# Channel-major self-attention products: paired causal products in two banks, column-tiled application, a running-sum scan for the normaliser, and a reordered output gate

A Trainium2 kernel in Tile, reviewed for correctness before it was run.

## The reference

~~~python
import numpy as np
import jax
import jax.numpy as jnp
def _softmax(x, axis=-1):
    return jax.nn.softmax(x, axis=axis)
def _gelu(x):
    return jax.nn.gelu(x, approximate=True)
def _silu(x):
    return jax.nn.silu(x)
def _sigmoid(x):
    return jax.nn.sigmoid(x)
def _layernorm(x, axis=-1, eps=1e-05):
    m = jnp.mean(x, axis=axis, keepdims=True)
    v = jnp.var(x, axis=axis, keepdims=True)
    return (x - m) / jnp.sqrt(v + eps)
def _scatter_add(tgt, idx, src, axis=0):
    return tgt.at[idx].add(src)
def _segment_sum(src, seg, n):
    return jax.ops.segment_sum(src, seg, n)
kernel_name = 'mk_decoder_preln_d1_seqx_r4_e13d2f'
def setup_inputs(seed: int=0):
    np.random.seed(seed)
    _w = jnp.asarray
    def _rec_inputs():
        import jax
        import jax.numpy as jnp
        _rk = jax.random.key(seed)
        x = 7.22e-05 + 1 * jax.random.normal(jax.random.fold_in(_rk, 1), (32, 256, 256), jnp.float32)
        _lenS = 256 - jax.random.randint(jax.random.fold_in(_rk, 7), (32,), 0, max(1, 256 // 4) + 1, jnp.int32)
        _lenS2 = 77 - jax.random.randint(jax.random.fold_in(_rk, 8), (32,), 0, max(1, 77 // 4) + 1, jnp.int32)
        _ctx_1024P = jax.random.normal(jax.random.fold_in(_rk, 11), (32, 16, 256), jnp.float32)
        _ctx_1024c = jax.random.dirichlet(jax.random.fold_in(_rk, 511), 0.3 * jnp.ones((16,), jnp.float32), (32, 77))
        _ctx_1024t = jnp.einsum('bsk,bkd->bsd', _ctx_1024c, _ctx_1024P)
        _ctx_1024t = _ctx_1024t * jax.lax.rsqrt(jnp.mean(jnp.square(_ctx_1024t)) + 1e-12) * 0.953939
        ctx_1024 = 4.13588e-05 + 0.999923 * (_ctx_1024t + 0.3 * jax.random.normal(jax.random.fold_in(_rk, 611), (32, 77, 256), jnp.float32))
        _validS = jnp.arange(256)[None, :] < _lenS[:, None]
        _validS2 = jnp.arange(77)[None, :] < _lenS2[:, None]
        _causal = jnp.tril(jnp.ones((256, 256), dtype=bool))
        mask_Bx1xSxS2_bk0 = jnp.logical_not(jnp.broadcast_to(_validS2[:, None, None, :], (32, 1, 256, 77)))
        return (x, ctx_1024, mask_Bx1xSxS2_bk0)
    x, ctx_1024, mask_Bx1xSxS2_bk0 = _rec_inputs()
    def _L0_attn_setup():
        import jax, jax.numpy as jnp
        import numpy as np
        H = 4
        M = 64
        KS = 4
        EPS = 1e-05
        BASE = 10000.0
        def _short_conv(x, w):
            B, T, D = x.shape
            xp = jnp.pad(x.transpose(0, 2, 1), ((0, 0), (0, 0), (w.shape[-1] - 1, 0)))
            y = jax.lax.conv_general_dilated(xp, w, (1,), 'VALID', dimension_numbers=('NCH', 'OIH', 'NCH'), feature_group_count=D)
            return jax.nn.silu(y).transpose(0, 2, 1)
        def _rope(q, k):
            T, hk = (q.shape[1], q.shape[-1])
            inv_freq = 1.0 / BASE ** (jnp.arange(0, hk, 2, dtype=jnp.float32) / hk)
            freqs = jnp.arange(T, dtype=jnp.float32)[:, None] * inv_freq[None, :]
            emb = jnp.concatenate([freqs, freqs], -1)
            cos = jnp.cos(emb)[None, :, None, :]
            sin = jnp.sin(emb)[None, :, None, :]
            def rot(x):
                x1, x2 = jnp.split(x, 2, -1)
                return jnp.concatenate([-x2, x1], -1)
            return (q * cos + rot(q) * sin, k * cos + rot(k) * sin)
        def _chunk_abc(q, k, v, s):
            B, T, Hn, Kd = q.shape
            scale = Kd ** (-0.5)
            to_t = lambda x: x.transpose(1, 0, 2, 3)
            q = to_t(q) * scale
            k = to_t(k)
            v = to_t(v)
            s = to_t(s)
            z = jax.lax.cumlogsumexp(s, axis=0)
            z_prev = jnp.concatenate([jnp.zeros_like(z[:1]), z[:-1]], 0)
            g = jnp.exp(z_prev - z)
            s_norm = jnp.exp(s - z)
            Mn, Vd = (s.shape[-1], v.shape[-1])
            hk0 = jnp.zeros((B, Hn, Kd, Mn), jnp.float32)
            def step1(hk, inp):
                qi, ki, si, gi = inp
                hk = hk * gi[:, :, None, :] + ki[..., None] * si[:, :, None, :]
                return (hk, jnp.einsum('bhk,bhkm->bhm', qi, hk))
            _, ok = jax.lax.scan(step1, hk0, (q, k, s_norm, g))
            qv = jax.nn.softmax(ok, -1)
            hv0 = jnp.zeros((B, Hn, Mn, Vd), jnp.float32)
            def step2(hv, inp):
                qvi, si, vi, gi = inp
                hv = hv * gi[..., None] + si[..., None] * vi[:, :, None, :]
                return (hv, jnp.einsum('bhm,bhmv->bhv', qvi, hv))
            _, ov = jax.lax.scan(step2, hv0, (qv, s_norm, v, g))
            return ov.transpose(1, 0, 2, 3)
        key = jax.random.key(seed)
        ks = jax.random.split(key, 11)
        B, T, D = (4, 512, 256)
        Kd, Vd = (128, 256)
        w = lambda k, shape: jax.random.normal(k, shape, jnp.float32) * 0.02
        return {'hidden_states': jax.random.normal(ks[0], (B, T, D), jnp.float32), 'Wq': w(ks[1], (D, Kd)), 'Wk': w(ks[2], (D, Kd)), 'Wv': w(ks[3], (D, Vd)), 'Ws': w(ks[4], (D, H * M)), 'Wg': w(ks[5], (D, Vd)), 'Wo': w(ks[6], (Vd, D)), 'qconv_w': w(ks[7], (Kd, 1, KS)), 'kconv_w': w(ks[8], (Kd, 1, KS)), 'vconv_w': w(ks[9], (Vd, 1, KS)), 'gnorm_w': jnp.ones((Vd // H,), jnp.float32)}
    _L0_attn_all = _L0_attn_setup()
    _L0_attn_in = {k: v for k, v in _L0_attn_all.items() if k in ('Wq', 'Wk', 'Wv', 'Ws', 'Wg', 'Wo', 'qconv_w', 'kconv_w', 'vconv_w', 'gnorm_w')}
    del _L0_attn_all
    def _L0_xattn_setup():
        import jax, jax.numpy as jnp
        import numpy as np
        D_MODEL = 256
        N_HEADS = 16
        D_HEAD = D_MODEL // N_HEADS
        B = 4
        S = 512
        NEG_INF = -10000000000.0
        key = jax.random.key(seed)
        ks = jax.random.split(key, 8)
        queries = jax.random.normal(ks[0], (B, S, D_MODEL), dtype=jnp.float32)
        keys = jax.random.normal(ks[1], (B, S, D_MODEL), dtype=jnp.float32)
        values = jax.random.normal(ks[2], (B, S, D_MODEL), dtype=jnp.float32)
        causal = jnp.tril(jnp.ones((S, S), dtype=bool))
        mask = jnp.broadcast_to(causal[None, None, :, :], (B, 1, S, S))
        sc = 1.0 / np.sqrt(D_MODEL)
        W_q = jax.random.normal(ks[3], (D_MODEL, D_MODEL), dtype=jnp.float32) * sc
        W_k = jax.random.normal(ks[4], (D_MODEL, D_MODEL), dtype=jnp.float32) * sc
        W_v = jax.random.normal(ks[5], (D_MODEL, D_MODEL), dtype=jnp.float32) * sc
        W_proj = jax.random.normal(ks[6], (D_MODEL, D_MODEL), dtype=jnp.float32) * sc
        b_proj = jnp.zeros((D_MODEL,), dtype=jnp.float32)
        return {'queries': queries, 'keys': keys, 'values': values, 'mask': mask, 'W_q': W_q, 'W_k': W_k, 'W_v': W_v, 'W_proj': W_proj, 'b_proj': b_proj}
    _L0_xattn_all = _L0_xattn_setup()
    _L0_xattn_in = {k: v for k, v in _L0_xattn_all.items() if k in ('W_q', 'W_k', 'W_v', 'W_proj', 'b_proj')}
    del _L0_xattn_all
    def _L0_ffn_setup():
        import jax, jax.numpy as jnp
        import numpy as np
        B, N, D, E, R, K = (4, 512, 256, 8, 64, 2)
        key = jax.random.key(seed)
        ks = jax.random.split(key, 5)
        scale = 0.02
        return {'x': jax.random.normal(ks[0], (B, N, D), dtype=jnp.float32), 'gate_w': jax.random.normal(ks[1], (D, E), dtype=jnp.float32) * scale, 'Wu': jax.random.normal(ks[2], (E, D, R), dtype=jnp.float32) * scale, 'Wv': jax.random.normal(ks[3], (E, D, R), dtype=jnp.float32) * scale, 'Wo': jax.random.normal(ks[4], (E, R, D), dtype=jnp.float32) * scale}
    _L0_ffn_all = _L0_ffn_setup()
    _L0_ffn_in = {k: v for k, v in _L0_ffn_all.items() if k in ('gate_w', 'Wu', 'Wv', 'Wo')}
    del _L0_ffn_all
    return {'x': x, 'ctx_1024': ctx_1024, 'mask_Bx1xSxS2_bk0': mask_Bx1xSxS2_bk0, 'L0_attn_Wq': _L0_attn_in['Wq'], 'L0_attn_Wk': _L0_attn_in['Wk'], 'L0_attn_Wv': _L0_attn_in['Wv'], 'L0_attn_Ws': _L0_attn_in['Ws'], 'L0_attn_Wg': _L0_attn_in['Wg'], 'L0_attn_Wo': _L0_attn_in['Wo'], 'L0_attn_qconv_w': _L0_attn_in['qconv_w'], 'L0_attn_kconv_w': _L0_attn_in['kconv_w'], 'L0_attn_vconv_w': _L0_attn_in['vconv_w'], 'L0_attn_gnorm_w': _L0_attn_in['gnorm_w'], 'L0_xattn_W_q': _L0_xattn_in['W_q'], 'L0_xattn_W_k': _L0_xattn_in['W_k'], 'L0_xattn_W_v': _L0_xattn_in['W_v'], 'L0_xattn_W_proj': _L0_xattn_in['W_proj'], 'L0_xattn_b_proj': _L0_xattn_in['b_proj'], 'L0_ffn_gate_w': _L0_ffn_in['gate_w'], 'L0_ffn_Wu': _L0_ffn_in['Wu'], 'L0_ffn_Wv': _L0_ffn_in['Wv'], 'L0_ffn_Wo': _L0_ffn_in['Wo']}
def reference(x, ctx_1024, mask_Bx1xSxS2_bk0, L0_attn_Wq, L0_attn_Wk, L0_attn_Wv, L0_attn_Ws, L0_attn_Wg, L0_attn_Wo, L0_attn_qconv_w, L0_attn_kconv_w, L0_attn_vconv_w, L0_attn_gnorm_w, L0_xattn_W_q, L0_xattn_W_k, L0_xattn_W_v, L0_xattn_W_proj, L0_xattn_b_proj, L0_ffn_gate_w, L0_ffn_Wu, L0_ffn_Wv, L0_ffn_Wo):
    import jax
    import jax.numpy as jnp
    def _L0_attn_ref(hidden_states, Wq, Wk, Wv, Ws, Wg, Wo, qconv_w, kconv_w, vconv_w, gnorm_w):
        import jax, jax.numpy as jnp
        import numpy as np
        H = 4
        M = 64
        KS = 4
        EPS = 1e-05
        BASE = 10000.0
        def _short_conv(x, w):
            B, T, D = x.shape
            xp = jnp.pad(x.transpose(0, 2, 1), ((0, 0), (0, 0), (w.shape[-1] - 1, 0)))
            y = jax.lax.conv_general_dilated(xp, w, (1,), 'VALID', dimension_numbers=('NCH', 'OIH', 'NCH'), feature_group_count=D)
            return jax.nn.silu(y).transpose(0, 2, 1)
        def _rope(q, k):
            T, hk = (q.shape[1], q.shape[-1])
            inv_freq = 1.0 / BASE ** (jnp.arange(0, hk, 2, dtype=jnp.float32) / hk)
            freqs = jnp.arange(T, dtype=jnp.float32)[:, None] * inv_freq[None, :]
            emb = jnp.concatenate([freqs, freqs], -1)
            cos = jnp.cos(emb)[None, :, None, :]
            sin = jnp.sin(emb)[None, :, None, :]
            def rot(x):
                x1, x2 = jnp.split(x, 2, -1)
                return jnp.concatenate([-x2, x1], -1)
            return (q * cos + rot(q) * sin, k * cos + rot(k) * sin)
        def _chunk_abc(q, k, v, s):
            B, T, Hn, Kd = q.shape
            scale = Kd ** (-0.5)
            to_t = lambda x: x.transpose(1, 0, 2, 3)
            q = to_t(q) * scale
            k = to_t(k)
            v = to_t(v)
            s = to_t(s)
            z = jax.lax.cumlogsumexp(s, axis=0)
            z_prev = jnp.concatenate([jnp.zeros_like(z[:1]), z[:-1]], 0)
            g = jnp.exp(z_prev - z)
            s_norm = jnp.exp(s - z)
            Mn, Vd = (s.shape[-1], v.shape[-1])
            hk0 = jnp.zeros((B, Hn, Kd, Mn), jnp.float32)
            def step1(hk, inp):
                qi, ki, si, gi = inp
                hk = hk * gi[:, :, None, :] + ki[..., None] * si[:, :, None, :]
                return (hk, jnp.einsum('bhk,bhkm->bhm', qi, hk))
            _, ok = jax.lax.scan(step1, hk0, (q, k, s_norm, g))
            qv = jax.nn.softmax(ok, -1)
            hv0 = jnp.zeros((B, Hn, Mn, Vd), jnp.float32)
            def step2(hv, inp):
                qvi, si, vi, gi = inp
                hv = hv * gi[..., None] + si[..., None] * vi[:, :, None, :]
                return (hv, jnp.einsum('bhm,bhmv->bhv', qvi, hv))
            _, ov = jax.lax.scan(step2, hv0, (qv, s_norm, v, g))
            return ov.transpose(1, 0, 2, 3)
        B, T, D = hidden_states.shape
        q = _short_conv(hidden_states @ Wq, qconv_w)
        k = _short_conv(hidden_states @ Wk, kconv_w)
        v = _short_conv(hidden_states @ Wv, vconv_w)
        hk = q.shape[-1] // H
        hv = v.shape[-1] // H
        q = q.reshape(B, T, H, hk)
        k = k.reshape(B, T, H, hk)
        v = v.reshape(B, T, H, hv)
        q, k = _rope(q, k)
        s = jnp.clip((hidden_states @ Ws).reshape(B, T, H, M), -32.0, 32.0)
        o = _chunk_abc(q, k, v, s)
        g = (hidden_states @ Wg).reshape(B, T, H, hv)
        var = jnp.mean(o * o, -1, keepdims=True)
        o = o * jax.lax.rsqrt(var + EPS) * gnorm_w
        o = o * jax.nn.silu(g)
        return o.reshape(B, T, H * hv) @ Wo
    def _L0_xattn_ref(queries, keys, values, mask, W_q, W_k, W_v, W_proj, b_proj):
        import jax, jax.numpy as jnp
        import numpy as np
        D_MODEL = 256
        N_HEADS = 16
        D_HEAD = D_MODEL // N_HEADS
        B = 4
        S = 512
        NEG_INF = -10000000000.0
        b, sq, _ = queries.shape
        Q = (queries @ W_q.T).reshape(b, sq, N_HEADS, D_HEAD).transpose(0, 2, 1, 3)
        K = (keys @ W_k.T).reshape(b, -1, N_HEADS, D_HEAD).transpose(0, 2, 1, 3)
        V = (values @ W_v.T).reshape(b, -1, N_HEADS, D_HEAD).transpose(0, 2, 1, 3)
        scale = jnp.sqrt(jnp.float32(D_HEAD))
        scores = jnp.einsum('bhqd,bhkd->bhqk', Q, K) / scale
        scores = jnp.where(mask, scores, NEG_INF)
        attention = jax.nn.softmax(scores, axis=-1)
        heads_out = jnp.einsum('bhqk,bhkd->bhqd', attention, V)
        heads_out = heads_out.transpose(0, 2, 1, 3).reshape(b, sq, D_MODEL)
        out = heads_out @ W_proj.T + b_proj
        return out
    def _L0_ffn_ref(x, gate_w, Wu, Wv, Wo):
        import jax, jax.numpy as jnp
        import numpy as np
        B, N, D, E, R, K = (4, 512, 256, 8, 64, 2)
        logits = jnp.einsum('bnd,de->bne', x, gate_w)
        topv, topi = jax.lax.top_k(logits, K)
        w = jax.nn.softmax(topv, axis=-1)
        u = jnp.einsum('bnd,edr->bner', x, Wu)
        v = jnp.einsum('bnd,edr->bner', x, Wv)
        s = jax.nn.silu(u) * v
        Y = jnp.einsum('bner,erd->bned', s, Wo)
        y_sel = jnp.take_along_axis(Y, topi[..., None], axis=2)
        out = jnp.einsum('bnkd,bnk->bnd', y_sel, w)
        return out
    x = x + _L0_attn_ref(_layernorm(x, axis=-1), L0_attn_Wq, L0_attn_Wk, L0_attn_Wv, L0_attn_Ws, L0_attn_Wg, L0_attn_Wo, L0_attn_qconv_w, L0_attn_kconv_w, L0_attn_vconv_w, L0_attn_gnorm_w)
    x = x + _L0_xattn_ref(_layernorm(x, axis=-1), ctx_1024, ctx_1024, mask_Bx1xSxS2_bk0, L0_xattn_W_q, L0_xattn_W_k, L0_xattn_W_v, L0_xattn_W_proj, L0_xattn_b_proj)
    x = x + _L0_ffn_ref(_layernorm(x, axis=-1), L0_ffn_gate_w, L0_ffn_Wu, L0_ffn_Wv, L0_ffn_Wo)
    return x
_drawn_inputs = setup_inputs
def setup_inputs(seed=0):
    import zlib
    import numpy as np
    out = dict(_drawn_inputs(seed))
    spreads = {'L0_attn_gnorm_w': (1.0, 0.6), 'L0_xattn_b_proj': (0.0, 0.1)}
    factors = {'L0_attn_Wq': 8.0,
     'L0_attn_Wk': 8.0,
     'L0_attn_Wv': 4.95,
     'L0_attn_Ws': 8.0,
     'L0_attn_Wg': 5.068,
     'L0_attn_Wo': 4.921,
     'L0_attn_qconv_w': 8.0,
     'L0_attn_kconv_w': 8.0,
     'L0_attn_vconv_w': 4.746,
     'L0_ffn_gate_w': 8.0,
     'L0_ffn_Wu': 8.0,
     'L0_ffn_Wv': 8.0,
     'L0_ffn_Wo': 8.0}
    for name, (base, spread) in spreads.items():
        noise = np.random.default_rng([zlib.crc32(name.encode()), seed]).standard_normal(out[name].shape)
        drawn = base * np.exp(spread * noise) if base else spread * noise
        out[name] = jnp.asarray(drawn.astype(out[name].dtype))
    for name, factor in factors.items():
        out[name] = (out[name] * factor).astype(out[name].dtype)
    return out
~~~

## The kernel before

This version passed the check below.

~~~python
from contextlib import ExitStack
import concourse.bass as bass
import concourse.tile as tile
from concourse import mybir
from concourse.bass import ts
from concourse._compat import with_exitstack
F32 = mybir.dt.float32
U8 = mybir.dt.uint8
AF = mybir.ActivationFunctionType
ALU = mybir.AluOpType
AX = mybir.AxisListType
PSUM = bass.MemoryType.PSUM
P = 128
G = 2
EPS = 1e-5
NEG = -1e10
H, HK, HV, M = 4, 32, 64, 64
ROPE_BASE = 10000.0
XH, XD = 16, 16
NE, R = 8, 64
C_ID = 0
C_MASK = C_ID + P
C_ROT = C_MASK + 3 * P
C_COS = C_ROT + P
C_SIN = C_COS + 256
C_BLK = C_SIN + 256
C_REV = C_BLK + 8
C_SEL = C_REV + NE
C_END = C_SEL + 4 * P
@with_exitstack
def decoder_layer(
    ctx: ExitStack,
    tc: tile.TileContext,
    x,
    ctxT,
    mask,
    wq,
    wk,
    wv,
    ws,
    wg,
    wo,
    qconv,
    kconv,
    vconv,
    gnorm,
    xwqT,
    xwkT,
    xwvT,
    xwpT,
    bproj,
    gate_w,
    ewu,
    ewv,
    ewo,
    consts,
    out,
):
    nc = tc.nc
    B, T, D = x.shape
    S2 = ctxT.shape[2]
    ND = D // P
    NTT = T // P
    J = G * NTT
    NTOK = G * T
    NG = B // G
    assert (T, D, J) == (256, 256, 4) and B % G == 0
    const = ctx.enter_context(tc.tile_pool(name="const", bufs=1))
    io = ctx.enter_context(tc.tile_pool(name="io", bufs=2))
    wk1 = ctx.enter_context(tc.tile_pool(name="work", bufs=2))
    small = ctx.enter_context(tc.tile_pool(name="small", bufs=4))
    ps1 = ctx.enter_context(tc.tile_pool(name="ps1", bufs=4, space=PSUM))
    ps2 = ctx.enter_context(tc.tile_pool(name="ps2", bufs=2, space=PSUM))
    def bank(name):
        return ps1.tile([P, 512], F32, tag="bank", name=name)
    def bank2(name):
        return ps2.tile([P, 2, 512], F32, tag="bank2", name=name)
    def work(shape, tag, bufs=None):
        return wk1.tile(shape, F32, tag=tag, name=tag, bufs=bufs)
    def load(g):
        xs = io.tile([P, J, D], F32, tag="xs", name="xs", bufs=4)
        nc.sync.dma_start(
            out=xs, in_=x[G * g : G * g + G].rearrange("b (t p) d -> p (b t) d", p=P)
        )
        cx = io.tile([P, ND, G, S2], F32, tag="cx", name="cx", bufs=3)
        mk = io.tile([P, J, S2], U8, tag="mk", name="mk", bufs=3)
        for b in range(G):
            nc.sync.dma_start(
                out=cx[:, :, b, :],
                in_=ctxT[G * g + b].rearrange("(c p) k -> p c k", p=P),
            )
            nc.sync.dma_start(
                out=mk[:, NTT * b : NTT * (b + 1), :],
                in_=mask[G * g + b, 0].rearrange("(t p) k -> p t k", p=P),
            )
        return xs, cx, mk
    loaded = load(0)
    cst = const.tile([P, C_END], F32, name="cst")
    nc.sync.dma_start(out=cst, in_=consts)
    ident = cst[:, C_ID : C_ID + P]
    cmask = cst[:, C_MASK : C_MASK + 3 * P]
    tri = cst[:, C_MASK : C_MASK + P]
    ones = cst[:, C_MASK + P : C_MASK + 2 * P]
    rot = cst[:, C_ROT : C_ROT + P]
    cos = cst[:, C_COS : C_COS + T]
    sin = cst[:, C_SIN : C_SIN + T]
    blk = cst[:, C_BLK : C_BLK + 8]
    rev = cst[:, C_REV : C_REV + NE]
    sel = cst[:NE, C_SEL : C_SEL + 4 * P]
    def weight(w, name):
        t = const.tile([P, w.shape[0] // P, w.shape[1]], F32, name=name)
        nc.sync.dma_start(out=t, in_=w.rearrange("(c p) n -> p c n", p=P))
        return t
    wq_s, wk_s, wv_s = weight(wq, "wq_s"), weight(wk, "wk_s"), weight(wv, "wv_s")
    ws_s, wg_s, wo_s = weight(ws, "ws_s"), weight(wg, "wg_s"), weight(wo, "wo_s")
    conv = const.tile([P, 4, 4], F32, name="conv")
    nc.sync.dma_start(out=conv[:, 0, :], in_=qconv.rearrange("p o k -> p (o k)"))
    nc.sync.dma_start(out=conv[:, 1, :], in_=kconv.rearrange("p o k -> p (o k)"))
    nc.sync.dma_start(
        out=conv[:, 2:4, :], in_=vconv.rearrange("(c p) o k -> p c (o k)", p=P)
    )
    gn = const.tile([P, 1], F32, name="gn")
    for i in range(P // HV):
        nc.sync.dma_start(
            out=gn[i * HV : (i + 1) * HV, :], in_=gnorm.rearrange("(v o) -> v o", o=1)
        )
    xq_s, xk_s = weight(xwqT, "xq_s"), weight(xwkT, "xk_s")
    xv_s, xp_s = weight(xwvT, "xv_s"), weight(xwpT, "xp_s")
    bp = const.tile([P, D], F32, name="bp")
    nc.sync.dma_start(
        out=bp, in_=bproj.rearrange("(o d) -> o d", o=1).to_broadcast([P, D])
    )
    gate_s = weight(gate_w, "gate_s")
    eu_s = const.tile([P, ND, NE, R], F32, name="eu_s")
    ev_s = const.tile([P, ND, NE, R], F32, name="ev_s")
    for c in range(ND):
        nc.sync.dma_start(out=eu_s[:, c], in_=ewu[:, ts(c, P), :].rearrange("e p r -> p e r"))
        nc.sync.dma_start(out=ev_s[:, c], in_=ewv[:, ts(c, P), :].rearrange("e p r -> p e r"))
    NEC = NE * R // P
    eo_s = const.tile([P, NEC, D], F32, name="eo_s")
    nc.sync.dma_start(
        out=eo_s, in_=ewo.rearrange("e r d -> (e r) d").rearrange("(c p) d -> p c d", p=P)
    )
    mhalf = const.tile([P, J * H], F32, name="mhalf")
    nc.vector.memset(mhalf, -0.5)
    nc.vector.tensor_scalar(wo_s, wo_s, gn, 0.5, ALU.mult, ALU.mult)
    def together(parts):
        live = [[0.0, i, n, part] for i, (part, n) in enumerate(parts)]
        while live:
            first = min(live)
            try:
                next(first[3])
            except StopIteration:
                live.remove(first)
                continue
            first[0] += 1.0 / first[2]
            yield
    def rsqrt(var, n, scale):
        t = small.tile([P, n], F32, tag=f"rs_t{n}", name="rs_t")
        nc.vector.tensor_scalar(t, var, scale, EPS, ALU.mult, ALU.add)
        r = small.tile([P, n], F32, tag=f"rs_r{n}", name="rs_r")
        nc.gpsimd.tensor_tensor(r, t, mhalf[:, :n], ALU.pow)
        return r
    def layernorm_T(xs, hT):
        st = small.tile([P, J, 6], F32, tag="ln_st", name="ln_st")
        mv = small.tile([P, J, 2], F32, tag="ln_mv", name="ln_mv")
        for j in range(J):
            nc.vector.bn_stats(st[:, j, :], xs[:, j, :])
            nc.vector.bn_aggr(mv[:, j, :], st[:, j, :])
        rstd = rsqrt(mv[:, :, 1], J, 1.0)
        yield
        for b in range(G):
            h = work([P, NTT, D], "ln_h")
            for t in range(NTT):
                j = NTT * b + t
                nc.vector.tensor_scalar(
                    h[:, t, :], xs[:, j, :], mv[:, j, 0:1], rstd[:, j : j + 1],
                    ALU.subtract, ALU.mult,
                )
            transpose_pair(h, hT[:, :, b * T : (b + 1) * T], "hT_ps")
            yield
    def project_T(hT, w, c, ps):
        for d in range(ND):
            nc.tensor.matmul(
                ps, lhsT=w[:, d, ts(c, P)], rhs=hT[:, d, :],
                start=(d == 0), stop=(d == ND - 1),
            )
    def project(hT, w, tiles, ps):
        n = w.shape[1]
        for i, j in enumerate(tiles):
            for d in range(n):
                nc.tensor.matmul(
                    ps[:, i, :], lhsT=hT[:, d, ts(j, P)], rhs=w[:, d, :],
                    start=(d == 0), stop=(d == n - 1),
                )
    def grid(ps, n):
        return ps.rearrange("p (t n) -> p t n", n=n)
    def causal_product(lhs, rhs, rows, b, dst):
        ps = bank("cp_ps")
        nc.tensor.matmul(
            ps[:, : 2 * P], lhsT=lhs[rows, b * T : b * T + P], rhs=rhs[rows, :],
            start=True, stop=True,
        )
        nc.tensor.matmul(
            ps[:, 2 * P : 3 * P], lhsT=lhs[rows, b * T + P : b * T + T], rhs=rhs[rows, P:T],
            start=True, stop=True,
        )
        nc.vector.tensor_tensor(dst, ps[:, : 3 * P], cmask, ALU.mult)
    def causal_apply(a, v, b, ps):
        for h in range(H):
            cols = slice(h * M, (h + 1) * M)
            nc.tensor.matmul(
                ps[:, 0, cols], lhsT=a[:, h, :P], rhs=v[:, 2 * b, cols], start=True, stop=True
            )
            nc.tensor.matmul(
                ps[:, 1, cols], lhsT=a[:, h, P : 2 * P], rhs=v[:, 2 * b, cols],
                start=True, stop=False,
            )
            nc.tensor.matmul(
                ps[:, 1, cols], lhsT=a[:, h, 2 * P :], rhs=v[:, 2 * b + 1, cols],
                start=False, stop=True,
            )
    def transpose_pair(src, dst, tag):
        ps = bank(tag)
        pv = grid(ps, 2 * P)
        for c in range(ND):
            for t in range(2):
                nc.tensor.transpose(pv[:, c, ts(t, P)], src[:, t, ts(c, P)], ident)
        nc.scalar.copy(dst, pv)
    def self_attention(xs):
        hT = work([P, ND, NTOK], "hT_a", 1)
        yield from layernorm_T(xs, hT)
        def conv_silu2(w, c, k, tag, bufs=1):
            ps = bank("pr_ps")
            project_T(hT, w, c, ps)
            px = grid(ps, T)
            y = work([P, G, T], "cv", 3)
            nc.scalar.activation(y, px, AF.Copy, scale=conv[:, k, 3:4])
            for s in range(1, 4):
                nc.vector.scalar_tensor_tensor(
                    y[:, :, s:], px[:, :, : T - s], conv[:, k, 3 - s : 4 - s], y[:, :, s:],
                    ALU.mult, ALU.add,
                )
            th = work([P, G, T], "cv", 3)
            nc.scalar.activation(th, y, AF.Tanh, scale=0.5)
            y2 = work([P, G, T], tag, bufs)
            nc.vector.scalar_tensor_tensor(y2, th, 1.0, y, ALU.add, ALU.mult)
            return y2
        def rope(y2, tag):
            ps = bank("rt_ps")
            nc.tensor.matmul(
                ps, lhsT=rot, rhs=y2.rearrange("p b t -> p (b t)"), start=True, stop=True
            )
            t1 = work([P, G, T], "rp", 2)
            nc.gpsimd.tensor_tensor(
                t1, y2, cos.unsqueeze(1).to_broadcast([P, G, T]), ALU.mult
            )
            t2 = work([P, G, T], "rp", 2)
            nc.vector.tensor_tensor(
                t2, grid(ps, T), sin.unsqueeze(1).to_broadcast([P, G, T]), ALU.mult
            )
            r = work([P, G, T], tag, 1)
            nc.gpsimd.tensor_tensor(r, t1, t2, ALU.add)
            return r.rearrange("p b t -> p (b t)")
        q2 = conv_silu2(wq_s, 0, 0, "cv_qk", 2)
        yield
        k2 = conv_silu2(wk_s, 0, 1, "cv_qk", 2)
        yield
        v2 = []
        for c in range(ND):
            y2 = conv_silu2(wv_s, c, 2 + c, f"cv_v{c}")
            v2.append(y2.rearrange("p b t -> p (b t)"))
            yield
        qT = rope(q2, "qT")
        yield
        kT = rope(k2, "kT")
        yield
        v = work([P, J, D], "v", 1)
        E = work([P, J, D], "E", 1)
        for b in range(G):
            ps = bank("v_ps")
            pv = grid(ps, D)
            for t in range(NTT):
                for c in range(ND):
                    nc.tensor.transpose(
                        pv[:, t, ts(c, P)], v2[c][:, ts(NTT * b + t, P)], ident
                    )
            nc.scalar.activation(v[:, NTT * b : NTT * (b + 1), :], pv, AF.Copy, scale=0.5)
            yield
            ps = bank("s_ps")
            pv = grid(ps, D)
            project(hT, ws_s, range(NTT * b, NTT * (b + 1)), pv)
            Eb = E[:, NTT * b : NTT * (b + 1), :]
            nc.vector.tensor_scalar(Eb, pv, -32.0, 32.0, ALU.max, ALU.min)
            nc.scalar.activation(Eb, Eb, AF.Exp)
            yield
        ET = work([P, ND, NTOK], "ET", 1)
        for c in range(ND):
            ps = bank("ET_ps")
            for j in range(J):
                nc.tensor.transpose(ps[:, ts(j, P)], E[:, j, ts(c, P)], ident)
            nc.scalar.copy(ET[:, c, :], ps)
            yield
        def sequence(b):
            A = work([P, H, 3 * P], "cp", 3)
            for h in range(H):
                causal_product(
                    kT, qT[:, b * T : (b + 1) * T], slice(h * HK, (h + 1) * HK), b, A[:, h, :]
                )
                yield
            ps = bank("Z_ps")
            pz = grid(ps, D)
            nc.tensor.matmul(pz[:, 0, :], lhsT=tri, rhs=E[:, 2 * b, :], start=True, stop=True)
            nc.tensor.matmul(pz[:, 1, :], lhsT=ones, rhs=E[:, 2 * b, :], start=True, stop=False)
            nc.tensor.matmul(
                pz[:, 1, :], lhsT=tri, rhs=E[:, 2 * b + 1, :], start=False, stop=True
            )
            Rz = work([P, NTT, D], "Rz")
            nc.vector.reciprocal(Rz, pz)
            yield
            ps = bank("ok_ps")
            po = grid(ps, D)
            causal_apply(A, E, b, po)
            ok = work([P, NTT * H, M], "ok")
            okf = ok.rearrange("p a m -> p (a m)")
            nc.vector.tensor_tensor(okf, ps, Rz.rearrange("p t n -> p (t n)"), ALU.mult)
            mx = small.tile([P, NTT * H], F32, tag="ok_mx", name="ok_mx")
            nc.vector.tensor_reduce(mx, ok, AX.X, ALU.max)
            nc.gpsimd.tensor_tensor(
                ok, ok, mx.unsqueeze(2).to_broadcast([P, NTT * H, M]), ALU.subtract
            )
            nc.scalar.activation(ok, ok, AF.Exp, scale=0.25 * HK**-0.5)
            sm = small.tile([P, NTT * H], F32, tag="ok_sm", name="ok_sm")
            nc.vector.tensor_reduce(sm, ok, AX.X, ALU.add)
            rs = small.tile([P, NTT * H], F32, tag="ok_rs", name="ok_rs")
            nc.vector.reciprocal(rs, sm)
            yield
            nc.gpsimd.tensor_tensor(okf, okf, Rz.rearrange("p t n -> p (t n)"), ALU.mult)
            WT = work([P, ND, T], "WT")
            transpose_pair(okf.rearrange("p (t n) -> p t n", t=NTT), WT, "WT_ps")
            yield
            PT = work([P, H, 3 * P], "cp", 3)
            for h in range(H):
                causal_product(
                    ET[:, h // 2, :], WT[:, h // 2, :],
                    slice((h % 2) * M, (h % 2) * M + M), b, PT[:, h, :],
                )
                yield
            ps = bank("ov_ps")
            causal_apply(PT, v, b, grid(ps, D))
            o = work([P, NTT * H, HV], "o")
            nc.vector.tensor_tensor(
                o, grid(ps, HV), rs.unsqueeze(2).to_broadcast([P, NTT * H, HV]), ALU.mult
            )
            yield
            sq = work([P, NTT * H, HV], "rp", 2)
            nc.gpsimd.tensor_tensor(sq, o, o, ALU.mult)
            ss = small.tile([P, NTT * H], F32, tag="o_ss", name="o_ss")
            nc.vector.tensor_reduce(ss, sq, AX.X, ALU.add)
            rstd = rsqrt(ss, NTT * H, 1.0 / HV)
            ps = bank("g_ps")
            project(hT, wg_s, range(NTT * b, NTT * (b + 1)), grid(ps, D))
            th = work([P, NTT * H, HV], "g_th")
            nc.scalar.activation(th, grid(ps, HV), AF.Tanh, scale=0.5)
            nc.vector.scalar_tensor_tensor(th, th, 1.0, grid(ps, HV), ALU.add, ALU.mult)
            nc.gpsimd.tensor_tensor(o, o, th, ALU.mult)
            nc.gpsimd.tensor_tensor(
                o, o, rstd.unsqueeze(2).to_broadcast([P, NTT * H, HV]), ALU.mult
            )
            yield
            oT = work([P, ND, T], "oT")
            transpose_pair(o.rearrange("p (t h) v -> p t (h v)", t=NTT), oT, "oT_ps")
            yield
            ps = bank("wo_ps")
            po = grid(ps, D)
            project(oT, wo_s, range(NTT), po)
            js = slice(NTT * b, NTT * (b + 1))
            nc.vector.tensor_tensor(xs[:, js, :], po, xs[:, js, :], ALU.add)
            yield
        yield from together([(sequence(b), 1) for b in range(G)])
    def cross_attention(xs, cx, mk):
        hT = work([P, ND, NTOK], "hT_x", 1)
        yield from layernorm_T(xs, hT)
        QT = work([P, ND, NTOK], "QT", 1)
        Kb = work([P, G, ND, 8, S2], "Kb", 1)
        for c in range(ND):
            ps = bank("Q_ps")
            project_T(hT, xq_s, c, ps)
            nc.scalar.copy(QT[:, c, :], ps)
            ps = bank("K_ps")
            for d in range(ND):
                nc.tensor.matmul(
                    ps[:, : G * S2], lhsT=xk_s[:, d, ts(c, P)],
                    rhs=cx[:, d].rearrange("p b k -> p (b k)"),
                    start=(d == 0), stop=(d == ND - 1),
                )
            for b in range(G):
                nc.vector.tensor_tensor(
                    Kb[:, b, c],
                    ps[:, ts(b, S2)].unsqueeze(1).to_broadcast([P, 8, S2]),
                    blk.unsqueeze(2).to_broadcast([P, 8, S2]),
                    ALU.mult,
                )
            yield
        V = work([S2, G, XH, XD + 1], "V", 1)
        nc.gpsimd.memset(V[:, :, :, XD : XD + 1], 1.0)
        ps = bank("V_ps")
        pv = grid(ps, D)
        for b in range(G):
            for d in range(ND):
                nc.tensor.matmul(
                    pv[:S2, b, :], lhsT=cx[:, d, b, :], rhs=xv_s[:, d, :],
                    start=(d == 0), stop=(d == ND - 1),
                )
        for b in range(G):
            nc.scalar.copy(
                V[:, b, :, :XD], pv[:S2, b, :].rearrange("k (h d) -> k h d", d=XD)
            )
        sc = float(XD) ** 0.5
        cap = work([P, J, S2], "cap", 1)
        nc.vector.tensor_scalar(cap, mk, 3e38, NEG * sc, ALU.mult, ALU.add)
        nc.gpsimd.tensor_tensor(xs, xs, bp.unsqueeze(1).to_broadcast([P, J, D]), ALU.add)
        yield
        def weights(j):
            b = j // NTT
            s = work([P, XH, S2], "s")
            for c in range(ND):
                ps = bank2("sc_ps")
                for q in range(2):
                    nc.tensor.matmul(
                        ps[:, q, : 4 * S2], lhsT=QT[:, c, ts(j, P)],
                        rhs=Kb[:, b, c, 4 * q : 4 * q + 4].rearrange("p h k -> p (h k)"),
                        start=True, stop=True,
                    )
                nc.vector.tensor_tensor(
                    s[:, 8 * c : 8 * c + 8, :].rearrange("p (q h) k -> p q h k", q=2),
                    ps[:, :, : 4 * S2].rearrange("p q (h k) -> p q h k", k=S2),
                    cap[:, j, :].unsqueeze(1).unsqueeze(1).to_broadcast([P, 2, 4, S2]),
                    ALU.min,
                )
                yield
            mx = small.tile([P, XH], F32, tag="s_mx", name="s_mx")
            nc.vector.tensor_reduce(mx, s, AX.X, ALU.max)
            nc.gpsimd.tensor_tensor(
                s, s, mx.unsqueeze(2).to_broadcast([P, XH, S2]), ALU.subtract
            )
            nc.scalar.activation(s, s, AF.Exp, scale=1.0 / sc)
            return s
        def values(j, s, ao):
            b, t = divmod(j, NTT)
            sT = []
            for c in range(ND):
                sTc = work([S2, 8, P], "sT", 2)
                ps = bank2("sT_ps")
                for h in range(8):
                    nc.tensor.transpose(
                        ps[:S2, h // 4, ts(h % 4, P)], s[:, 8 * c + h, :], ident
                    )
                nc.scalar.copy(
                    sTc.rearrange("k h q -> k (h q)"),
                    ps[:S2].rearrange("k a n -> k (a n)"),
                )
                sT.append(sTc)
                yield
            ps = bank("av_ps")
            pa = ps[:, : XH * (XD + 1)].rearrange("p (h d) -> p h d", d=XD + 1)
            for h in range(XH):
                nc.tensor.matmul(
                    pa[:, h, :], lhsT=sT[h // 8][:, h % 8, :], rhs=V[:, b, h, :],
                    start=True, stop=True,
                )
            rs = small.tile([P, XH, 1], F32, tag="av_rs", name="av_rs")
            nc.vector.reciprocal(rs, pa[:, :, XD : XD + 1])
            nc.vector.tensor_tensor(
                ao[:, t, :].rearrange("p (h d) -> p h d", d=XD), pa[:, :, :XD],
                rs.to_broadcast([P, XH, XD]), ALU.mult,
            )
            yield
        s = yield from weights(0)
        for j in range(J):
            b, t = divmod(j, NTT)
            if t == 0:
                ao = work([P, NTT, D], "ao", 1)
            s_next = (yield from weights(j + 1)) if j + 1 < J else None
            yield from values(j, s, ao)
            s = s_next
            if t < NTT - 1:
                continue
            aoT = work([P, ND, T], "aoT", 1)
            transpose_pair(ao, aoT, "aoT_ps")
            yield
            ps = bank("pj_ps")
            po = grid(ps, D)
            project(aoT, xp_s, range(NTT), po)
            js = slice(NTT * b, NTT * (b + 1))
            nc.vector.tensor_tensor(xs[:, js, :], po, xs[:, js, :], ALU.add)
            yield
    def experts(xs, g):
        hT = work([P, ND, NTOK], "hT_e", 1)
        yield from layernorm_T(xs, hT)
        def row(tag, n=NE):
            return small.tile([P, J, n], F32, tag=tag, name=tag, bufs=2)
        def wide(a):
            return a.to_broadcast([P, J, NE])
        ps = bank("lg_ps")
        pl = ps[:, : J * NE].rearrange("p (j e) -> p j e", e=NE)
        for j in range(J):
            for d in range(ND):
                nc.tensor.matmul(
                    pl[:, j, :], lhsT=hT[:, d, ts(j, P)], rhs=gate_s[:, d, :],
                    start=(d == 0), stop=(d == ND - 1),
                )
        lg = row("lg")
        nc.scalar.copy(lg, pl)
        yield
        revb = rev.unsqueeze(1).to_broadcast([P, J, NE])
        def top(l, n):
            m = row(f"tp_m{n}", 1)
            nc.vector.tensor_reduce(m, l, AX.X, ALU.max)
            hot = row(f"tp_h{n}")
            nc.vector.tensor_tensor(hot, l, wide(m), ALU.is_equal)
            nc.vector.tensor_tensor(hot, hot, revb, ALU.mult)
            first = row(f"tp_f{n}", 1)
            nc.vector.tensor_reduce(first, hot, AX.X, ALU.max)
            nc.vector.tensor_tensor(hot, hot, wide(first), ALU.is_equal)
            return m, hot
        m1, hot1 = top(lg, 1)
        l2 = row("lg2")
        nc.vector.scalar_tensor_tensor(l2, hot1, -3e38, lg, ALU.mult, ALU.add)
        m2, hot2 = top(l2, 2)
        w1, w2 = row("tp_w1", 1), row("tp_w2", 1)
        nc.vector.tensor_tensor(w2, m2, m1, ALU.subtract)
        nc.scalar.activation(w2, w2, AF.Exp)
        nc.vector.tensor_scalar(w1, w2, 1.0, None, ALU.add)
        nc.vector.reciprocal(w1, w1)
        nc.vector.tensor_tensor(w2, w2, w1, ALU.mult)
        wt = row("tp_wt")
        nc.vector.tensor_tensor(wt, hot1, wide(w1), ALU.mult)
        nc.vector.tensor_tensor(hot2, hot2, wide(w2), ALU.mult)
        nc.vector.tensor_tensor(wt, wt, hot2, ALU.add)
        yield
        ps = bank("wt_ps")
        for j in range(J):
            nc.tensor.transpose(ps[:NE, ts(j, P)], wt[:, j, :], ident)
        wT = work([NE, NTOK], "wT", 1)
        nc.scalar.copy(wT, ps[:NE, :])
        yield
        sT = work([P, NEC, NTOK], "esT", 1)
        for c in range(NEC):
            pu = bank("u_ps")
            project_T(hT, eu_s.rearrange("p d e r -> p d (e r)"), c, pu)
            pv = bank("ev_ps")
            project_T(hT, ev_s.rearrange("p d e r -> p d (e r)"), c, pv)
            pw = bank("w_ps")
            nc.tensor.matmul(pw, lhsT=sel[:, ts(c, P)], rhs=wT, start=True, stop=True)
            th = work([P, NTOK], "e_th")
            nc.scalar.activation(th, pu, AF.Tanh, scale=0.5)
            nc.vector.scalar_tensor_tensor(th, th, 1.0, pu, ALU.add, ALU.mult)
            nc.vector.tensor_tensor(th, th, pv, ALU.mult)
            nc.vector.tensor_tensor(sT[:, c, :], th, pw, ALU.mult)
            yield
        for b in range(G):
            ps = bank("eo_ps")
            po = grid(ps, D)
            project(sT, eo_s, range(NTT * b, NTT * (b + 1)), po)
            js = slice(NTT * b, NTT * (b + 1))
            nc.vector.tensor_tensor(xs[:, js, :], po, xs[:, js, :], ALU.add)
        nc.sync.dma_start(
            out=out[G * g : G * g + G].rearrange("b (t p) d -> p (b t) d", p=P), in_=xs
        )
    flow = {}
    for r in range(NG + 2):
        stages = []
        if r < NG:
            flow[r] = loaded
            if r + 1 < NG:
                loaded = load(r + 1)
            stages.append((self_attention(flow[r][0]), 45))
        if 0 <= r - 1 < NG:
            stages.append((cross_attention(*flow[r - 1]), 30))
        if 0 <= r - 2 < NG:
            stages.append((experts(flow.pop(r - 2)[0], r - 2), 10))
        for _ in together(stages):
            pass
def _constants():
    import numpy as np
    c = np.zeros((P, C_END), np.float32)
    p = np.arange(P)
    c[:, C_ID : C_ID + P] = np.eye(P)
    tri = (p[None, :] >= p[:, None]).astype(np.float32)
    c[:, C_MASK : C_MASK + 3 * P] = np.concatenate([tri, np.ones((P, P), np.float32), tri], 1)
    half = HK // 2
    for i in range(P):
        if i % HK < half:
            c[i + half, C_ROT + i] = -1.0
        else:
            c[i - half, C_ROT + i] = 1.0
    f32 = np.float32
    inv = f32(1.0) / f32(ROPE_BASE) ** (np.arange(0, HK, 2, dtype=f32) / f32(HK))
    ang = (np.arange(256, dtype=f32)[None, :] * inv[p % half][:, None]).astype(f32)
    c[:, C_COS : C_COS + 256] = np.cos(ang)
    c[:, C_SIN : C_SIN + 256] = np.sin(ang)
    c[p, C_BLK + p // XD] = 1.0
    c[:, C_REV : C_REV + NE] = NE - np.arange(NE)
    for k in range(4 * P):
        c[k // R, C_SEL + k] = 0.5
    return c
_IN = [
    "x", "ctx_1024", "mask_Bx1xSxS2_bk0",
    "L0_attn_Wq", "L0_attn_Wk", "L0_attn_Wv", "L0_attn_Ws", "L0_attn_Wg", "L0_attn_Wo",
    "L0_attn_qconv_w", "L0_attn_kconv_w", "L0_attn_vconv_w", "L0_attn_gnorm_w",
    "L0_xattn_W_q", "L0_xattn_W_k", "L0_xattn_W_v", "L0_xattn_W_proj", "L0_xattn_b_proj",
    "L0_ffn_gate_w", "L0_ffn_Wu", "L0_ffn_Wv", "L0_ffn_Wo",
]
_TRANSPOSED = {
    "ctx_1024", "L0_xattn_W_q", "L0_xattn_W_k", "L0_xattn_W_v", "L0_xattn_W_proj",
}
def kernel(**inputs):
    import numpy as np
    import concourse.bacc as bacc
    from concourse.bass_utils import run_bass_kernel_spmd
    nc = bacc.Bacc("TRN2", target_bir_lowering=False, num_devices=1)
    arrays, args = {}, []
    def given(name, a):
        a = np.ascontiguousarray(a)
        arrays[name] = a
        args.append(
            nc.dram_tensor(name, a.shape, mybir.dt.from_np(a.dtype), kind="ExternalInput").ap()
        )
    for name in _IN:
        a = np.asarray(inputs[name])
        if name in _TRANSPOSED:
            a = np.swapaxes(a, -1, -2)
        given(f"in_{name}_dram", a)
    given("in_constants_dram", _constants())
    shape = np.asarray(inputs["x"]).shape
    args.append(nc.dram_tensor("out_0_dram", shape, F32, kind="ExternalOutput").ap())
    with tile.TileContext(nc) as tc:
        decoder_layer(tc, *args)
    r = run_bass_kernel_spmd(nc, [arrays], core_ids=[0])
    return r.results[0]["out_0_dram"]
~~~

## The change

The change reworks the gated slot attention so that the two causal applications produce transposed results, with channels on partitions and tokens on the free axis. Two heads then share one pass of the array by writing different partition halves. Causal products of two heads go into the two banks of one tile and are masked by a single Vector instruction. The normaliser becomes a Vector scan over the already transposed exponentials, and the softmax divisor moves ahead of the second product, so the output only needs a transpose, a square and the gate.

~~~diff
--- before.py
+++ after.py
@@ -194,40 +194,39 @@
                     start=(d == 0), stop=(d == n - 1),
                 )
     def grid(ps, n):
         return ps.rearrange("p (t n) -> p t n", n=n)
-    def causal_product(lhs, rhs, rows, b, dst):
-        ps = bank("cp_ps")
-        nc.tensor.matmul(
-            ps[:, : 2 * P], lhsT=lhs[rows, b * T : b * T + P], rhs=rhs[rows, :],
-            start=True, stop=True,
+    def causal_products(pairs, b, dst):
+        ps = bank2("cp_ps")
+        for first, last, i0, t0 in ((0, 2 * P, 0, 0), (2 * P, 3 * P, P, P)):
+            for u, (lhs, rhs, rows) in enumerate(pairs):
+                nc.tensor.matmul(
+                    ps[:, u, first:last],
+                    lhsT=lhs[rows, b * T + i0 : b * T + i0 + P], rhs=rhs[rows, t0:T],
+                    start=True, stop=True,
+                )
+        nc.vector.tensor_tensor(
+            dst, ps[:, :, : 3 * P], cmask.unsqueeze(1).to_broadcast([P, 2, 3 * P]), ALU.mult
         )
-        nc.tensor.matmul(
-            ps[:, 2 * P : 3 * P], lhsT=lhs[rows, b * T + P : b * T + T], rhs=rhs[rows, P:T],
-            start=True, stop=True,
-        )
-        nc.vector.tensor_tensor(dst, ps[:, : 3 * P], cmask, ALU.mult)
-    def causal_apply(a, v, b, ps):
-        for h in range(H):
-            cols = slice(h * M, (h + 1) * M)
-            nc.tensor.matmul(
-                ps[:, 0, cols], lhsT=a[:, h, :P], rhs=v[:, 2 * b, cols], start=True, stop=True
-            )
-            nc.tensor.matmul(
-                ps[:, 1, cols], lhsT=a[:, h, P : 2 * P], rhs=v[:, 2 * b, cols],
-                start=True, stop=False,
-            )
-            nc.tensor.matmul(
-                ps[:, 1, cols], lhsT=a[:, h, 2 * P :], rhs=v[:, 2 * b + 1, cols],
-                start=False, stop=True,
-            )
-    def transpose_pair(src, dst, tag):
+    def causal_apply_T(a, v, b, ps):
+        for c in range(ND):
+            for i, first, last, t0 in ((0, 0, 2 * P, 0), (1, 2 * P, 3 * P, P)):
+                for u in range(2):
+                    h = 2 * c + u
+                    nc.tensor.matmul(
+                        ps[64 * u : 64 * u + 64, c, t0:],
+                        lhsT=v[:, NTT * b + i, h * M : (h + 1) * M],
+                        rhs=a[:, h, first:last], start=(i == 0), stop=(i == 1),
+                    )
+    def transposed_pair(src, tag):
         ps = bank(tag)
         pv = grid(ps, 2 * P)
         for c in range(ND):
             for t in range(2):
                 nc.tensor.transpose(pv[:, c, ts(t, P)], src[:, t, ts(c, P)], ident)
-        nc.scalar.copy(dst, pv)
+        return pv
+    def transpose_pair(src, dst, tag):
+        nc.scalar.copy(dst, transposed_pair(src, tag))
     def self_attention(xs):
         hT = work([P, ND, NTOK], "hT_a", 1)
         yield from layernorm_T(xs, hT)
         def conv_silu2(w, c, k, tag, bufs=1):
@@ -300,31 +299,32 @@
             for j in range(J):
                 nc.tensor.transpose(ps[:, ts(j, P)], E[:, j, ts(c, P)], ident)
             nc.scalar.copy(ET[:, c, :], ps)
             yield
+        RzT = work([P, ND, NTOK], "RzT", 1)
+        for c in range(ND):
+            for b in range(G):
+                nc.vector.tensor_tensor_scan(
+                    RzT[:, c, b * T : (b + 1) * T], ones[:, :1].to_broadcast([P, T]),
+                    ET[:, c, b * T : (b + 1) * T], 0.0, ALU.mult, ALU.add,
+                )
+            nc.vector.reciprocal(RzT[:, c, :], RzT[:, c, :])
+            yield
         def sequence(b):
+            tok = slice(b * T, (b + 1) * T)
             A = work([P, H, 3 * P], "cp", 3)
-            for h in range(H):
-                causal_product(
-                    kT, qT[:, b * T : (b + 1) * T], slice(h * HK, (h + 1) * HK), b, A[:, h, :]
-                )
+            for h in range(0, H, 2):
+                rows = [slice(i * HK, (i + 1) * HK) for i in (h, h + 1)]
+                causal_products([(kT, qT[:, tok], r) for r in rows], b, A[:, h : h + 2, :])
                 yield
-            ps = bank("Z_ps")
-            pz = grid(ps, D)
-            nc.tensor.matmul(pz[:, 0, :], lhsT=tri, rhs=E[:, 2 * b, :], start=True, stop=True)
-            nc.tensor.matmul(pz[:, 1, :], lhsT=ones, rhs=E[:, 2 * b, :], start=True, stop=False)
-            nc.tensor.matmul(
-                pz[:, 1, :], lhsT=tri, rhs=E[:, 2 * b + 1, :], start=False, stop=True
-            )
-            Rz = work([P, NTT, D], "Rz")
-            nc.vector.reciprocal(Rz, pz)
-            yield
             ps = bank("ok_ps")
-            po = grid(ps, D)
-            causal_apply(A, E, b, po)
+            causal_apply_T(A, E, b, grid(ps, T))
+            okT = work([P, ND, T], "okT")
+            nc.vector.tensor_tensor(okT, grid(ps, T), RzT[:, :, tok], ALU.mult)
+            yield
             ok = work([P, NTT * H, M], "ok")
             okf = ok.rearrange("p a m -> p (a m)")
-            nc.vector.tensor_tensor(okf, ps, Rz.rearrange("p t n -> p (t n)"), ALU.mult)
+            transpose_pair(okT, okf.rearrange("p (t n) -> p t n", t=NTT), "ok_ps")
             mx = small.tile([P, NTT * H], F32, tag="ok_mx", name="ok_mx")
             nc.vector.tensor_reduce(mx, ok, AX.X, ALU.max)
             nc.gpsimd.tensor_tensor(
                 ok, ok, mx.unsqueeze(2).to_broadcast([P, NTT * H, M]), ALU.subtract
@@ -334,42 +334,46 @@
             nc.vector.tensor_reduce(sm, ok, AX.X, ALU.add)
             rs = small.tile([P, NTT * H], F32, tag="ok_rs", name="ok_rs")
             nc.vector.reciprocal(rs, sm)
             yield
-            nc.gpsimd.tensor_tensor(okf, okf, Rz.rearrange("p t n -> p (t n)"), ALU.mult)
+            nc.gpsimd.tensor_tensor(
+                ok, ok, rs.unsqueeze(2).to_broadcast([P, NTT * H, M]), ALU.mult
+            )
             WT = work([P, ND, T], "WT")
-            transpose_pair(okf.rearrange("p (t n) -> p t n", t=NTT), WT, "WT_ps")
+            pv = transposed_pair(okf.rearrange("p (t n) -> p t n", t=NTT), "WT_ps")
+            nc.vector.tensor_tensor(WT, pv, RzT[:, :, tok], ALU.mult)
             yield
             PT = work([P, H, 3 * P], "cp", 3)
-            for h in range(H):
-                causal_product(
-                    ET[:, h // 2, :], WT[:, h // 2, :],
-                    slice((h % 2) * M, (h % 2) * M + M), b, PT[:, h, :],
+            for c in range(ND):
+                rows = [slice(i * M, (i + 1) * M) for i in range(2)]
+                causal_products(
+                    [(ET[:, c, :], WT[:, c, :], r) for r in rows], b, PT[:, 2 * c : 2 * c + 2, :]
                 )
                 yield
             ps = bank("ov_ps")
-            causal_apply(PT, v, b, grid(ps, D))
-            o = work([P, NTT * H, HV], "o")
-            nc.vector.tensor_tensor(
-                o, grid(ps, HV), rs.unsqueeze(2).to_broadcast([P, NTT * H, HV]), ALU.mult
-            )
-            yield
-            sq = work([P, NTT * H, HV], "rp", 2)
-            nc.gpsimd.tensor_tensor(sq, o, o, ALU.mult)
-            ss = small.tile([P, NTT * H], F32, tag="o_ss", name="o_ss")
-            nc.vector.tensor_reduce(ss, sq, AX.X, ALU.add)
-            rstd = rsqrt(ss, NTT * H, 1.0 / HV)
+            causal_apply_T(PT, v, b, grid(ps, T))
+            ovT = work([P, ND, T], "okT")
+            nc.scalar.copy(ovT, grid(ps, T))
+            yield
             ps = bank("g_ps")
             project(hT, wg_s, range(NTT * b, NTT * (b + 1)), grid(ps, D))
             th = work([P, NTT * H, HV], "g_th")
             nc.scalar.activation(th, grid(ps, HV), AF.Tanh, scale=0.5)
             nc.vector.scalar_tensor_tensor(th, th, 1.0, grid(ps, HV), ALU.add, ALU.mult)
-            nc.gpsimd.tensor_tensor(o, o, th, ALU.mult)
+            yield
+            po = transposed_pair(ovT, "o_ps").rearrange("p t (h v) -> p (t h) v", v=HV)
+            sq = work([P, NTT * H, HV], "rp", 2)
+            nc.scalar.activation(sq, po, AF.Square)
+            o = work([P, NTT * H, HV], "o")
+            nc.vector.tensor_tensor(o, po, th, ALU.mult)
+            ss = small.tile([P, NTT * H], F32, tag="o_ss", name="o_ss")
+            nc.vector.tensor_reduce(ss, sq, AX.X, ALU.add)
+            rstd = rsqrt(ss, NTT * H, 1.0 / HV)
             nc.gpsimd.tensor_tensor(
                 o, o, rstd.unsqueeze(2).to_broadcast([P, NTT * H, HV]), ALU.mult
             )
             yield
-            oT = work([P, ND, T], "oT")
+            oT = work([P, ND, T], "WT")
             transpose_pair(o.rearrange("p (t h) v -> p t (h v)", t=NTT), oT, "oT_ps")
             yield
             ps = bank("wo_ps")
             po = grid(ps, D)
~~~

## The check

The check is the build for the chip, then a run in the instruction-level simulator with its race detector on. The run must end, and the outputs must be finite and agree with the reference within bounds. The ways it can end:

A. it passes
B. a data race: two accesses to the same memory (SBUF, PSUM or DRAM) that nothing orders, a PSUM bank conflict among them
C. a semaphore race: a wait that different increments can meet, or an increment or clear that is not ordered with a wait and can change what the wait sees
D. deadlock or hang: instructions wait on each other for ever, whether the build finds the cycle, the simulator stops, or the run times out
E. NaN or inf turns up in an output or on the way
F. wrong values: finite, but they differ from the reference by more than the check allows
G. a read of memory that was never written or still holds another tile's data, or an access out of bounds
H. the build refuses the kernel: no space, an operand or instruction that the hardware rules do not allow, or a check of the builder such as low-precision accumulation
I. the chip stops the program with an error

## The review, before the run

**PSUM accumulation in `causal_apply_T` (least trusted).**
- For each `c`, the order is `i=0,u=0`; `i=0,u=1`; `i=1,u=0`; `i=1,u=1`, so two groups are open in one bank at once.
- They write `ps[64 * u : 64 * u + 64, c, t0:]`, which is quadrants 0–1 for `u=0` and 2–3 for `u=1`. By the Trainium skill's PSUM page, a start clears written-bits per bank and written quadrant, so the `u=1` start leaves the bits of `u=0` alone.
- The `i=1` matmul covers only columns 128–255. Their bits were set by `i=0`, so it adds there. Columns 0–127 need no second term.
- The `c=1` start clears the bits of `c=0` in the same bank, but `c=0` is finished and its data stays.
- The stop matmul covers half of what the start covered. A strict group check would object, but the hardware rule does not.

**Array tiling.** A 64-column output at partition 64 with K=128 is a legal column tile. In `causal_products`, `u=0` and `u=1` use different row groups but different banks. Both writes into one bank come from the same row group.

**Two readers of one bank.** `nc.scalar.activation(sq, po, AF.Square)` and `nc.vector.tensor_tensor(o, po, th, ALU.mult)` read the same bank on two engines with no data dependency. Unordered, this is a collision even as read against read. Tile serialises same-bank pairs of two engines within a tensor, so it should insert an order. The older double read of `g_ps` was ordered through `th`.

**Indices.**
- `A[:, h, :2P]` holds source tile 0 against all 256 tokens. `2P:3P` holds source tile 1 against tokens 128–255. `cmask` is tri, ones, tri. This matches `rhs=rhs[rows, t0:T]` and `a[:, h, first:last]`.
- Output channel is `128c + 64u + m = 64h + m`, the layout of `ET` and `RzT`.
- `transposed_pair` on `okT` gives token block by channel, which is the `(t h) m` order of `ok`. On `okf` it gives channel block by token, which matches `RzT[:, :, tok]`.
- The rearrange of `po` to `p (t h) v` merges strides 256 and 64×4, so it is contiguous.

**Scan.** With op0 `mult` by ones and op1 `add`, the state is the running sum of `ET` from 0.0. It restarts for each `b`, and the ones operand is a column of the constant block. All exponentials exceed exp(-32), so the reciprocal is finite.

**Algebra.** `rs` is now applied to `ok` before `WT` instead of to the output, which is linear. `sq` therefore squares the normalised value that RMS needs. The 0.25 scale and the 0.5 folded into `wo_s` are unchanged.

**Slots.**
- The sequences alternate strictly between `b=0` and `b=1`.
- `okT` (2 slots): the `ovT` tiles come after both transposes of `okT`.
- `WT` (2 slots): the `oT` tiles come after the last `PT` products.
- `cp` (3 slots): `PT1` reuses `A0`, last read in the first apply.
- `g_th`, `o`, `ok` and `rp` have at most two live tiles. `RzT` has one slot and is last read before the next group starts.
- Every PSUM tile is finished before its segment yields. Banks are 4 + 2×2 = 8.

**Space.** `Rz` (4 KiB) and `oT` (4 KiB) leave; `RzT` (4 KiB) and `okT` (4 KiB) arrive. The total is unchanged.

**Uninitialised reads.** All 512 columns on 128 partitions of the apply bank are written. Only columns 0–383 of each product bank are read, and all of them are written.

**Engine rules.** GpSimd touches only SBUF. Each Vector instruction has at most one PSUM input, and its operands start at partition 0.

**Numerics.** Summation order changes. A near-tie in the top-2 routing is a small risk.

A 0.72, B 0.07, C 0.01, D 0.03, E 0.01, F 0.05, G 0.02, H 0.08, I 0.01

Forecast: A

## The result

The version passed the check. It also gave the right result on a Trainium2 chip.

## Why

The build, the simulator with its race detector, and the comparison with the reference all passed. A Trainium2 chip also gave the right result. No variant of the new lines is shown, so every slip named below is not run.

**Accumulation in one bank.** `grid(ps, T)` splits one 2 KiB bank into `c=0` (columns 0–255) and `c=1` (columns 256–511).
- In `causal_apply_T` the loop over `c` is outermost, so all four matmuls of `c=0` are issued before the first start of `c=1`.
- Within one `c`, two groups are open together, but `ps[64 * u : 64 * u + 64, c, t0:]` puts them on different 32-partition quadrants.
- The Trainium skill's PSUM page says a start clears the written-bits over the whole bank, but only on the quadrants it writes. The start of `u=1` therefore cannot disturb `u=0`, and the `i=1` matmul adds on columns 128–255.
- With the loop over `i` outermost, the start of `c=1` would clear the bits of `c=0` on the same quadrants. The later `i=1` matmul of `c=0` would then overwrite tokens 128–255 instead of adding, and the part from source tile 0 would be lost (not run).

**Two heads per product tile.** In `causal_products` the heads read different rows, so they use different row groups.
- Each head writes its own bank of `bank2`, through `ps[:, u, first:last]`. Both writes into a bank come from the same rows.
- The second start in a bank clears bits only. Nothing accumulates there, so the first product keeps its data.
- Two heads at 384 fp32 columns each would need 3072 bytes, so one bank could not hold them.

**Two readers of `po`.** `nc.scalar.activation(sq, po, AF.Square)` and `nc.vector.tensor_tensor(o, po, th, ALU.mult)` read one bank on two engines, and no data passes between them.
- The code has no explicit order here. Tile serialises same-bank accesses of two engines within a tensor, and the passing check agrees with that. The order it generated is not shown.

**Layout.** The transposed product puts channel `128c + 64u + m` on partition `64u + m` of block `c`. With `h = 2 * c + u` this equals `64h + m`, the row order of `ET` and so of `RzT`.
- `transpose_pair(okT, ...)` yields token block by channel, the `(t h) m` order that the reductions over `ok` need.
- `transposed_pair` on `okf` returns channel block by token, which meets `RzT[:, :, tok]`.

**Normaliser.** The scan forms a running sum of `ET`, with 0.0 as the initial value and one call per `b`. A single scan over both batch elements would have carried the first one's sum into the second (not run). The clip at -32 keeps every exponential at about 1e-14 or more, so the reciprocal stays finite.

**Softmax divisor.** `rs` now multiplies `ok` before the second product. That product is linear, so the result matches dividing afterwards. `sq` is taken from the already divided value, before the gate, as the RMS requires.

**Slots.** The two sequences alternate segment by segment.
- In the first group the fourth `cp` tile, `PT` of the second sequence, needs a slot back, and the first sequence's `A` is the earliest to free one. That tile was last read in `causal_apply_T(A, E, b, grid(ps, T))`, which stands earlier in the code.
- `ovT` follows both transposes of `okT`, and `oT` follows the last products that read `WT`.
- Every PSUM tile is consumed before its segment yields.

The evidence does not give the margin against the error bound or the timing. It also does not say how any checker treats a group whose stop covers fewer columns than its start, beyond accepting it here.

## On a chip

A simulator pass alone leaves open whether the silicon keeps the written-bits per quadrant as the code needs, and whether the two readers of `po` stay apart. The Trainium skill's PSUM page says that a collision between two readers ends in an error status and mostly in wrong data. For this version the reported right result on a Trainium2 chip supports both, without a trace to show the order.

## The review in hindsight

The forecast was right. The deciding step was the walk through `causal_apply_T`: "so the `u=1` start leaves the bits of `u=0` alone", together with "The `c=1` start clears the bits of `c=0` in the same bank, but `c=0` is finished and its data stays". Together with the line that `i=0` set the bits of columns 128–255, they settle whether the `i=1` matmul adds or overwrites, and they follow from the output partitions, the loop order and the clearing rule of the PSUM page.

The review named the partial stop as a possible objection; the check accepted it. For the two readers of `po` it rested on what Tile guarantees, since no line of the kernel orders them, and it said so. The slot and layout counts hold when worked through again. No real flaw shows.

## What to carry to other kernels

When accumulation groups share a PSUM bank, list every start in issue order and ask which bank and quadrants it clears while another group is still open. The PSUM page treats groups on separate quadrants of a bank as independent; for groups that share a quadrant and differ only in columns, check that no start is issued while another of them is open. When a product is turned to channel-major, follow one head and one token through each transpose to the scale factor it meets. Where two engines read one bank with no data between them, name what orders them.
